# A change to a kernel

A Trainium2 kernel in Tile for eight cores. Each change is traced through the code before it is run; then its result is given, and at the end why.

## The inputs

From the reference program:

~~~python
kernel_name = 'mk_conv_seq_d1_conv_nhwc64_3f3014'
_drawn_inputs = setup_float32
def setup_float32(seed: int = 0):
    np.random.seed(seed)
    _w = jnp.asarray
    def _rec_inputs():
        import jax
        import jax.numpy as jnp
        _gk = jax.random.key(0)
        x = -8.161e-05 + 0.9999 * jax.random.normal(jax.random.fold_in(_gk, 1), (8, 512, 207, 64), jnp.float32)
        return x
    x = _rec_inputs()
    def _L0_conv_setup():
        import jax, jax.numpy as jnp
        import numpy as np
        from jax import lax
        _DEC_LO = np.array([-0.010597401784997278, 0.032883011666982945, 0.030841381835986965, -0.18703481171888114, -0.02798376941698385, 0.6308807679295904, 0.7148465705525415, 0.23037781330885523], dtype=np.float32)
        _DEC_HI = np.array([-0.23037781330885523, 0.7148465705525415, -0.6308807679295904, -0.02798376941698385, 0.18703481171888114, 0.030841381835986965, -0.032883011666982945, -0.010597401784997278], dtype=np.float32)
        _L = 8
        _LEVEL = 3
        _ANA_K = jnp.asarray(np.stack([_DEC_LO[::-1].copy(), _DEC_HI[::-1].copy()]))[:, None, :]
        _SYN_K = jnp.asarray(np.stack([_DEC_LO, _DEC_HI]))[None, :, :]
        def _dwt(sig):
            out = lax.conv_general_dilated(sig[:, None, :], _ANA_K, (2,), [(_L - 2, _L - 1)], dimension_numbers=('NCH', 'OIH', 'NCH'))
            return (out[:, 0], out[:, 1])
        def _idwt(ca, cd):
            lhs = jnp.stack([ca, cd], axis=1)
            out = lax.conv_general_dilated(lhs, _SYN_K, (1,), [(1, 1)], lhs_dilation=(2,), dimension_numbers=('NCH', 'OIH', 'NCH'))
            return out[:, 0]
        key = jax.random.key(0)
        ks = jax.random.split(key, 4)
        B, T, N, D = (8, 512, 207, 64)
        x = jax.random.normal(ks[0], (B, T, N, D), dtype=jnp.float32)
        component_weights = jax.random.normal(ks[1], (_LEVEL + 1, 1, 1, D, 1), dtype=jnp.float32) * 0.2
        proj_w = jax.random.normal(ks[2], (D, D), dtype=jnp.float32) * (1.0 / np.sqrt(D).astype(np.float32))
        proj_b = jax.random.normal(ks[3], (D,), dtype=jnp.float32) * 0.01
        return {'x': x, 'component_weights': component_weights, 'proj_w': proj_w, 'proj_b': proj_b}
    _L0_conv_all = _L0_conv_setup()
    _L0_conv_in = {k: v for k, v in _L0_conv_all.items() if k in ('component_weights', 'proj_w', 'proj_b', )}
    del _L0_conv_all
    return {
        "x": x,
        "L0_conv_component_weights": _L0_conv_in["component_weights"],
        "L0_conv_proj_w": _L0_conv_in["proj_w"],
        "L0_conv_proj_b": _L0_conv_in["proj_b"],
    }
def setup_float32(seed=0):
    import zlib
    import numpy as np
    out = dict(_drawn_inputs(seed))
    spreads = {}
    factors = {'L0_conv_proj_b': 4.73}
    for name, (base, spread) in spreads.items():
        noise = np.random.default_rng([zlib.crc32(name.encode()), seed]).standard_normal(out[name].shape)
        drawn = base * np.exp(spread * noise) if base else spread * noise
        out[name] = jnp.asarray(drawn.astype(out[name].dtype))
    for name, factor in factors.items():
        out[name] = (out[name] * factor).astype(out[name].dtype)
    return out
def setup_inputs():
    return {k: jnp.asarray(v).astype(jnp.bfloat16) for k, v in setup_float32(0).items()}
~~~

## The kernel

This version passes the check below.

~~~python
import numpy as np
import ml_dtypes
from concourse import mybir
import concourse.bass as bass
from concourse.libnrt import (
    PhysicalAddress,
    get_dma_mask_from_physical,
    logical_to_physical_core_id,
)
T, N, D, B = 512, 207, 64, 8
NC = 107
KT = 5
WIDTHS = (14, 14, 27, 52)
PAIRS = [(0, 0), (1, 0), (1, 1), (2, 1), (2, 2), (3, 2), (3, 3), (4, 3)]
BIAS_PAIRS = {(0, 0), (2, 1), (2, 2), (4, 3)}
G = 8
CW = G * D
N0 = 32
NB0 = 26
NS = 4
WORKERS = 7
ORDER = (1, 4, 5, 2, 3, 6, 7)
OPENING = [
    ("own", 0), (0, 1), (0, 4), (0, 2), (0, 5), (0, 3), (0, 6), (1, 1), (0, 7), (1, 4), (1, 5), (1, 2), ("own", 1),
    (1, 3), (1, 6), (1, 7), (2, 1), (2, 4), (2, 2), (2, 5), ("own", 2), (2, 3), (2, 6), (3, 1), (2, 7), (3, 4), (3, 5),
    ("own", 3), (3, 2), (3, 3), (3, 6), (3, 7),
]
def input_shard_spec():
    return {}
def _analysis(filt, n):
    m = (n + 13 - 8) // 2 + 1
    a = np.zeros((m, n))
    k = filt[::-1]
    for i in range(m):
        for j in range(8):
            t = 2 * i - 6 + j
            if 0 <= t < n:
                a[i, t] = k[j]
    return a
def _matrices():
    lo = np.array([-0.010597401784997278, 0.032883011666982945, 0.030841381835986965, -0.18703481171888114,
                   -0.02798376941698385, 0.6308807679295904, 0.7148465705525415, 0.23037781330885523], np.float32).astype(np.float64)
    hi = np.array([-0.23037781330885523, 0.7148465705525415, -0.6308807679295904, -0.02798376941698385,
                   0.18703481171888114, 0.030841381835986965, -0.032883011666982945, -0.010597401784997278], np.float32).astype(np.float64)
    l1, h1 = _analysis(lo, T), _analysis(hi, T)
    l2, h2 = _analysis(lo, l1.shape[0]), _analysis(hi, l1.shape[0])
    l3, h3 = _analysis(lo, l2.shape[0]), _analysis(hi, l2.shape[0])
    bands = [l3 @ l2 @ l1, h3 @ l2 @ l1, h2 @ l1, h1]
    a = np.zeros((KT, NC, T))
    off = 0
    for band, w in zip(bands, WIDTHS):
        for k, rows in enumerate(np.array_split(np.arange(band.shape[0]), KT)):
            a[k, off:off + len(rows)] = band[rows]
        off += w
    for k in range(KT):
        for j in range(4):
            assert (k, j) in PAIRS or not a[k, :, j * 128:(j + 1) * 128].any()
    ana = np.zeros((128, len(PAIRS), NC), np.float32)
    syn = np.zeros((NC + 1, len(PAIRS), 128), np.float32)
    for p, (k, j) in enumerate(PAIRS):
        blk = a[k, :, j * 128:(j + 1) * 128]
        ana[:, p, :] = blk.T
        syn[:NC, p, :] = blk
        if (k, j) in BIAS_PAIRS:
            syn[NC, p, :] = 1.0
    return ana.astype(ml_dtypes.bfloat16), syn.astype(ml_dtypes.bfloat16)
def _onehot():
    e = np.zeros((128, KT * NC), np.float32)
    for k in range(KT):
        off = k * NC
        for i, w in enumerate(WIDTHS):
            e[i, off:off + w] = 1.0
            off += w
    return e
def _spans(total, first):
    out, at = [], 0
    while at < total:
        g = first.pop(0) if first else G
        start = min(at, total - g)
        out.append((start, g, at - start))
        at = start + g
    return out
def _worker_chunks():
    return [(True, *c) for c in _spans(NB0, [4, 6])] + [(False, *c) for c in _spans(N, [])]
def _start(core):
    return core * 207 // 8
def _units(chunks):
    return [(0, (0, 1)), (0, (2, 3))] + [(c, (0, 1, 2, 3)) for c in range(1, len(chunks))]
def kernel(tc, ins, outs):
    nc = tc.nc
    bf, f32 = mybir.dt.bfloat16, mybir.dt.float32
    x, out = ins["x"], outs[0]
    cw, pw, pb = (ins["L0_conv_" + k][:] for k in ("component_weights", "proj_w", "proj_b"))
    ana_np, syn_np = _matrices()
    b16 = ml_dtypes.bfloat16
    ana_d = nc.inline_tensor(ana_np, name="ana_c")
    syn_d = nc.inline_tensor(syn_np, name="syn_c")
    misc_d = nc.inline_tensor(np.concatenate([np.eye(128), _onehot()], 1).astype(b16), name="misc_c")
    chunks = _worker_chunks()
    FIRST = sum(c[0] for c in chunks)
    units = _units(chunks)
    R = len(units)
    with (
        tc.sbuf_pool(name="const", bufs=1) as const,
        tc.sbuf_pool(name="slots", bufs=1) as slotp,
        tc.sbuf_pool(name="xin", bufs=6) as xp,
        tc.sbuf_pool(name="ct", bufs=2) as ctp,
        tc.sbuf_pool(name="yout", bufs=4) as yp,
        tc.psum_pool(name="ps1", bufs=2) as ps1p,
        tc.psum_pool(name="ps1b", bufs=1) as ps1bp,
        tc.psum_pool(name="ps2", bufs=2) as ps2p,
        tc.psum_pool(name="ps2b", bufs=1) as ps2bp,
        tc.psum_pool(name="ps3", bufs=2) as ps3p,
    ):
        ana = const.tile([128, len(PAIRS), NC], bf, name="ana")
        syn = const.tile([NC + 1, len(PAIRS), 128], bf, name="syn")
        misc = const.tile([128, 128 + KT * NC], bf, name="misc")
        eye, onehot = misc[:, :128], misc[0:4, 128:]
        pws = const.tile([64, 2, 64], bf, name="pws")
        cws = const.tile([4, 2, 64], bf, name="cws")
        zz = const.tile([128, CW], bf, name="zz")
        zz2 = const.tile([128, 8], bf, name="zz2")
        pblk = const.tile([128, 128], bf, name="pblk")
        scale = const.tile([128, KT, NC], f32, name="scale")
        cps = const.tile([NC + 1, 2, KT, CW], bf, name="cps")
        slots = [[slotp.tile([128, 4 * CW], bf, name=f"slot{w}_{s}") for s in range(NS)] for w in range(WORKERS)]
        with tc.manual_schedule():
            nc.vector.memset(zz[:], 0.0)
            warm = ps3p.tile([128, CW], f32, name="ps3")
            for i in range(8):
                nc.tensor.matmul(warm[:], lhsT=zz[:, :128], rhs=zz[:], start=True, stop=True)
            nc.scalar.dma_start(out=cws[:], in_=cw.rearrange("l a b d c -> (l a b) (d c)").unsqueeze(1).to_broadcast([4, 2, 64]))
            nc.scalar.dma_start(out=misc[:], in_=misc_d[:])
            nc.scalar.dma_start(out=ana[:], in_=ana_d[:])
            nc.scalar.dma_start(out=pws[:], in_=pw.unsqueeze(1).to_broadcast([64, 2, 64]))
            nc.scalar.dma_start(out=syn[:], in_=syn_d[:])
            pid = nc.partition_id()
            nc.gpsimd.dma_start(
                out=cps[NC:NC + 1, :, :, :].rearrange("p b k (g d) -> p (b k g) d", g=G),
                in_=pb.rearrange("(o d) -> o d", o=1).unsqueeze(1).to_broadcast([1, 2 * KT * G, D]),
            )
            nc.scalar.copy(zz2[:], zz[:, :8])
            nc.vector.memset(pblk[:], 0.0)
            sa = ps1p.tile([128, 4 * NC], f32, name="a1")
            sb = ps1bp.tile([128, NC], f32, name="b1")
            cw2 = cws[:].rearrange("p a d -> p (a d)")
            nc.tensor.matmul(sa[:], lhsT=cw2, rhs=onehot[:, :4 * NC], start=True, stop=True)
            nc.tensor.matmul(sb[:], lhsT=cw2, rhs=onehot[:, 4 * NC:], start=True, stop=True)
            nc.vector.tensor_copy(scale[:, 0:4, :], sa[:].rearrange("p (k c) -> p k c", k=4))
            nc.vector.tensor_copy(scale[:, 4, :], sb[:])
            pst = ps2p.tile([128, 64], f32, name="a2")
            nc.tensor.matmul(pst[:], lhsT=pws[:].rearrange("p a d -> p (a d)"), rhs=eye[0:64, 0:64], start=True, stop=True)
            nc.vector.tensor_copy(pblk[0:64, 0:64], pst[0:64, :])
            nc.vector.tensor_copy(pblk[64:128, 64:128], pst[64:128, :])
        count = [0]
        class Chunk:
            def __init__(self, xt, yflat, n):
                self.xt, self.cols, self.gs = xt, n * D, n // 2
                self.y = yflat.rearrange("p (j c) -> p j c", j=4)
                self.cp = cps[:, count[0] % 2]
                count[0] += 1
                self.ct = ctp.tile([128, 4, KT, NC], bf, name="ct")
                self.b1 = self.b2 = None
            def analyse(self, g):
                if self.b1 is None:
                    self.b1 = ps1bp.tile([128, 4, NC], f32, name="b1")
                a1 = ps1p.tile([128, 4, NC], f32, name="a1")
                for p, (k, j) in enumerate(PAIRS):
                    first = p == 0 or PAIRS[p - 1][0] != k
                    last = p == len(PAIRS) - 1 or PAIRS[p + 1][0] != k
                    dst = a1[:, k, :] if k < 4 else self.b1[:, g, :]
                    nc.tensor.matmul(dst, lhsT=self.xt[:, j, g * 128:(g + 1) * 128], rhs=ana[:, p, :], start=first, stop=last)
                nc.vector.tensor_tensor(out=self.ct[:, g, 0:4, :], in0=a1[:], in1=scale[:, 0:4, :], op=mybir.AluOpType.mult)
                nc.vector.tensor_tensor(out=self.ct[:, g, 4, :], in0=self.b1[:, g, :], in1=scale[:, 4, :], op=mybir.AluOpType.mult)
            def project(self, g):
                if self.b2 is None:
                    self.b2 = ps2bp.tile([NC, 4, 128], f32, name="b2")
                a2 = ps2p.tile([NC, 4, 128], f32, name="a2")
                for k in range(KT):
                    dst = a2[:, k, :] if k < 4 else self.b2[:, g, :]
                    nc.tensor.matmul(dst, lhsT=self.ct[:, g, k, :], rhs=pblk[:], start=True, stop=True)
                nc.scalar.copy(self.cp[0:NC, 0:4, g * 128:(g + 1) * 128], a2[:])
                if g == self.gs - 1:
                    nc.scalar.copy(self.cp[0:NC, 4, :self.cols].rearrange("p (g c) -> p g c", g=self.gs), self.b2[:, :self.gs, :])
            def synthesise(self):
                out = []
                for j in range(4):
                    a3 = ps3p.tile([128, CW], f32, name="ps3")
                    a3 = a3[:, :self.cols]
                    nc.tensor.matmul(a3, lhsT=eye, rhs=self.xt[:, j, :self.cols], start=True, stop=False)
                    mine = [p for p in range(len(PAIRS)) if PAIRS[p][1] == j]
                    for p in mine:
                        nc.tensor.matmul(a3, lhsT=syn[:, p, :], rhs=self.cp[:, PAIRS[p][0], :self.cols], start=False, stop=p == mine[-1])
                    out.append(nc.scalar.copy(self.y[:, j, :], a3) if j % 2 else nc.vector.tensor_copy(self.y[:, j, :], a3))
                return out
        def compute(xt, yflat, n):
            ch = Chunk(xt, yflat, n)
            for g in range(ch.gs):
                ch.analyse(g)
                ch.project(g)
            return ch.synthesise()
        def store(eng, b, n0, end, src, c0, js=(0, 1, 2, 3), n=None):
            n = n or end
            eng.dma_start(
                out=out[b, js[0] * 128:(js[-1] + 1) * 128, n0 + c0:n0 + end, :].rearrange("(j p) n d -> p j (n d)", p=128),
                in_=src.rearrange("p (j c) -> p j c", j=len(js))[:, :, c0 * D:end * D],
            )
        def load_chunk(c, after=None):
            b0, n0, n, _ = chunks[c]
            if b0:
                src = x[0, :, bass.ds(start + n0, n), :]
            else:
                src = x[bass.ds(pid, 1), :, n0:n0 + n, :].rearrange("o t n d -> (o t) n d")
            xt = xp.tile([128, 4, CW], bf, name="xt")
            load = nc.sync.dma_start(out=xt[:, :, :n * D], in_=src.rearrange("(j p) n d -> p j (n d)", p=128))
            if after is not None:
                for ins in after:
                    tc.add_manual_dep(load.ins, ins.ins.name, mybir.DependencyInfo(mybir.DependencyClass.Sync, mybir.DependencyReason.DATA),
                                      reason="keep the queue free for the sends")
            return xt
        start = (pid * 207) // 8
        xts = [load_chunk(c) for c in range(FIRST)]
        ys = [const.tile([128, 4 * chunks[c][2] * D], bf, name=f"y{c}") for c in range(FIRST)]
        done = []
        with tc.manual_schedule(engines={mybir.EngineType.PE, mybir.EngineType.Activation, mybir.EngineType.DVE}):
            chs = [Chunk(xts[0], ys[0][:], chunks[0][2])]
            chs[0].analyse(0)
            chs[0].analyse(1)
            for c in range(FIRST):
                ch = chs[c]
                for g in range(ch.gs):
                    if g >= 2:
                        ch.analyse(g)
                    ch.project(g)
                if c + 1 < FIRST:
                    chs.append(Chunk(xts[c + 1], ys[c + 1][:], chunks[c + 1][2]))
                    chs[-1].analyse(0)
                    chs[-1].analyse(1)
                done.append(ch.synthesise())
        nsem = WORKERS * NS + NS + 1
        with tc.collective(
            replica_groups=[list(range(8))],
            shared_outs=[s[:] for ws in slots for s in ws],
            sems=nsem,
        ) as cc:
            recv = [[cc.sems[w * NS + s] for s in range(NS)] for w in range(WORKERS)]
            credit = cc.sems[WORKERS * NS:WORKERS * NS + NS]
            hello = cc.sems[WORKERS * NS + NS]
            def rank_of(arm):
                return arm.logical % 8
            def phys_of(arm, rank):
                return logical_to_physical_core_id(arm.logical - arm.logical % 8 + rank, arm.node_id_4)
            engines_of = {w: (16 if w < 4 else 8) for w in range(1, 8)}
            with tc.If(pid == 0, preferred_fallthrough_block=False) as cmp, tc.manual_schedule(engines={mybir.EngineType.SP, mybir.EngineType.Pool}):
                def own(c):
                    _, n0, n, c0 = chunks[c]
                    last = c == FIRST - 1
                    store(nc.sync, 0, n0, n - (NB0 - _start(1) if last else 0), ys[c][:, :4 * n * D], c0, n=n)
                def take(i, w):
                    c, js = units[i]
                    b0, n0, n, c0 = chunks[c]
                    slot = slots[w - 1][i % NS]
                    cc.wait_inc(recv[w - 1][i % NS], engines_of[w], acquire=[slot[:]])
                    store(nc.sync, 0 if b0 else w, (_start(w) if b0 else 0) + n0, n, slot[:, :len(js) * n * D], c0, js)
                def credits(i):
                    if i + NS < R:
                        for arm in tc.SwitchCoreId([mybir.EngineType.Pool]):
                            if rank_of(arm) == 0:
                                for w in ORDER:
                                    pa = PhysicalAddress.from_phys(phys_of(arm, w), node_id=arm.node_id_4)
                                    mask = get_dma_mask_from_physical(arm.pa.phys, phys_of(arm, w))
                                    cc.remote_sem_update(credit[i % NS], pid=pa.pnc, routing_id=pa.rid,
                                                         dma_engine_mask=1 << (mask.bit_length() - 1),
                                                         release=[slots[w - 1][i % NS][:]])
                for step in OPENING:
                    own(step[1]) if step[0] == "own" else take(*step)
                for i in range(R):
                    if i >= NS:
                        for w in ORDER:
                            take(i, w)
                    credits(i)
                cc.wait_inc(hello, WORKERS, block_collective=True)
            with cmp.Else():
                for arm in tc.SwitchCoreId([mybir.EngineType.Pool]):
                    if rank_of(arm):
                        dst = phys_of(arm, 0)
                        pa = PhysicalAddress.from_phys(dst, node_id=arm.node_id_4)
                        mask = get_dma_mask_from_physical(arm.pa.phys, dst)
                        cc.remote_sem_update(hello, pid=pa.pnc, routing_id=pa.rid, dma_engine_mask=1 << (mask.bit_length() - 1))
                ahead = 3
                i = 0
                for c, (b0, n0, n, c0) in enumerate(chunks):
                    if c < FIRST:
                        y = ys[c]
                    else:
                        y = yp.tile([128, 4 * CW], bf, name="y")
                        done.append(compute(xts[c], y[:, :4 * n * D], n))
                    if FIRST <= c + ahead < len(chunks):
                        xts.append(load_chunk(c + ahead, done[c]))
                    while i < R and units[i][0] == c:
                        js = units[i][1]
                        s = i % NS
                        if i >= NS:
                            cc.wait_inc(credit[s], 1, block_collective=True)
                        for arm in tc.SwitchCoreId([mybir.EngineType.Pool]):
                            r = rank_of(arm)
                            if r:
                                dst = phys_of(arm, 0)
                                pa = PhysicalAddress.from_phys(dst, node_id=arm.node_id_4)
                                cc.remote_dma(slots[r - 1][s][:, :len(js) * n * D], y[:, js[0] * n * D:(js[-1] + 1) * n * D],
                                              remote_sem=recv[r - 1][s], pid=pa.pnc, routing_id=pa.rid,
                                              dma_engine_mask=get_dma_mask_from_physical(arm.pa.phys, dst))
                        i += 1
~~~

## The check

Each version is built for the chip and then run in the instruction-level simulator with its race detector on. The run must end, and the outputs must be finite and agree with the reference within bounds. A version can fail by a data race, a semaphore race, a deadlock, NaN or inf, wrong values, a read of memory that it has not written, or a refusal by the build. The simulator fills memory that was never written with NaN and refuses most reads of bytes that still belong to an earlier tile. Tile gives a tile its slot at its first write; tiles of one tag take their slots in the order in which the code first writes them, while other ready work may be reordered; a deadlock over slots is found when the kernel is built.

## Change 1, to the kernel above

~~~diff
--- before.py
+++ after.py
@@ -21,7 +21,8 @@
 WORKERS = 7
 ORDER = (1, 4, 5, 2, 3, 6, 7)
 OPENING = [
-    ("own", 0), (0, 1), (0, 4), (0, 2), (0, 5), (0, 3), (0, 6), (1, 1), (0, 7), (1, 4), (1, 5), (1, 2), ("own", 1),
+    ("own", 0, (0, 1)), (0, 1), ("own", 0, (2, 3)), (0, 4), (0, 2), (0, 5), (0, 3), (0, 6), (1, 1), (0, 7), (1, 4), (1, 5),
+    (1, 2), ("own", 1),
     (1, 3), (1, 6), (1, 7), (2, 1), (2, 4), (2, 2), (2, 5), ("own", 2), (2, 3), (2, 6), (3, 1), (2, 7), (3, 4), (3, 5),
     ("own", 3), (3, 2), (3, 3), (3, 6), (3, 7),
 ]
@@ -127,7 +128,7 @@
         with tc.manual_schedule():
             nc.vector.memset(zz[:], 0.0)
             warm = ps3p.tile([128, CW], f32, name="ps3")
-            for i in range(8):
+            for _ in range(6):
                 nc.tensor.matmul(warm[:], lhsT=zz[:, :128], rhs=zz[:], start=True, stop=True)
             nc.scalar.dma_start(out=cws[:], in_=cw.rearrange("l a b d c -> (l a b) (d c)").unsqueeze(1).to_broadcast([4, 2, 64]))
             nc.scalar.dma_start(out=misc[:], in_=misc_d[:])
@@ -146,6 +147,8 @@
             cw2 = cws[:].rearrange("p a d -> p (a d)")
             nc.tensor.matmul(sa[:], lhsT=cw2, rhs=onehot[:, :4 * NC], start=True, stop=True)
             nc.tensor.matmul(sb[:], lhsT=cw2, rhs=onehot[:, 4 * NC:], start=True, stop=True)
+            for _ in range(2):
+                nc.tensor.matmul(warm[:], lhsT=zz[:, :128], rhs=zz[:], start=True, stop=True)
             nc.vector.tensor_copy(scale[:, 0:4, :], sa[:].rearrange("p (k c) -> p k c", k=4))
             nc.vector.tensor_copy(scale[:, 4, :], sb[:])
             pst = ps2p.tile([128, 64], f32, name="a2")
@@ -159,19 +162,26 @@
                 self.y = yflat.rearrange("p (j c) -> p j c", j=4)
                 self.cp = cps[:, count[0] % 2]
                 count[0] += 1
-                self.ct = ctp.tile([128, 4, KT, NC], bf, name="ct")
-                self.b1 = self.b2 = None
-            def analyse(self, g):
-                if self.b1 is None:
+                self.ct = None
+                self.a1, self.b1, self.b2 = {}, None, None
+            def analyse(self, g, part):
+                if part == 0:
+                    self.a1[g] = ps1p.tile([128, 4, NC], f32, name="a1")
+                elif self.b1 is None:
                     self.b1 = ps1bp.tile([128, 4, NC], f32, name="b1")
-                a1 = ps1p.tile([128, 4, NC], f32, name="a1")
                 for p, (k, j) in enumerate(PAIRS):
-                    first = p == 0 or PAIRS[p - 1][0] != k
-                    last = p == len(PAIRS) - 1 or PAIRS[p + 1][0] != k
-                    dst = a1[:, k, :] if k < 4 else self.b1[:, g, :]
-                    nc.tensor.matmul(dst, lhsT=self.xt[:, j, g * 128:(g + 1) * 128], rhs=ana[:, p, :], start=first, stop=last)
-                nc.vector.tensor_tensor(out=self.ct[:, g, 0:4, :], in0=a1[:], in1=scale[:, 0:4, :], op=mybir.AluOpType.mult)
-                nc.vector.tensor_tensor(out=self.ct[:, g, 4, :], in0=self.b1[:, g, :], in1=scale[:, 4, :], op=mybir.AluOpType.mult)
+                    if (k == 4) == part:
+                        first = p == 0 or PAIRS[p - 1][0] != k
+                        last = p == len(PAIRS) - 1 or PAIRS[p + 1][0] != k
+                        dst = self.b1[:, g, :] if part else self.a1[g][:, k, :]
+                        nc.tensor.matmul(dst, lhsT=self.xt[:, j, g * 128:(g + 1) * 128], rhs=ana[:, p, :], start=first, stop=last)
+            def weigh(self, g, part):
+                if self.ct is None:
+                    self.ct = ctp.tile([128, 4, KT, NC], bf, name="ct")
+                if part == 0:
+                    nc.vector.tensor_tensor(out=self.ct[:, g, 0:4, :], in0=self.a1[g][:], in1=scale[:, 0:4, :], op=mybir.AluOpType.mult)
+                else:
+                    nc.vector.tensor_tensor(out=self.ct[:, g, 4, :], in0=self.b1[:, g, :], in1=scale[:, 4, :], op=mybir.AluOpType.mult)
             def project(self, g):
                 if self.b2 is None:
                     self.b2 = ps2bp.tile([NC, 4, 128], f32, name="b2")
@@ -196,7 +206,9 @@
         def compute(xt, yflat, n):
             ch = Chunk(xt, yflat, n)
             for g in range(ch.gs):
-                ch.analyse(g)
+                for part in range(2):
+                    ch.analyse(g, part)
+                    ch.weigh(g, part)
                 ch.project(g)
             return ch.synthesise()
         def store(eng, b, n0, end, src, c0, js=(0, 1, 2, 3), n=None):
@@ -223,19 +235,27 @@
         ys = [const.tile([128, 4 * chunks[c][2] * D], bf, name=f"y{c}") for c in range(FIRST)]
         done = []
         with tc.manual_schedule(engines={mybir.EngineType.PE, mybir.EngineType.Activation, mybir.EngineType.DVE}):
-            chs = [Chunk(xts[0], ys[0][:], chunks[0][2])]
-            chs[0].analyse(0)
-            chs[0].analyse(1)
-            for c in range(FIRST):
-                ch = chs[c]
+            chs = [Chunk(xts[c], ys[c][:], chunks[c][2]) for c in range(FIRST)]
+            def begin(ch):
+                ch.analyse(0, 0)
+                ch.analyse(0, 1)
+                ch.analyse(1, 0)
+                ch.weigh(0, 0)
+                ch.weigh(0, 1)
+                ch.weigh(1, 0)
+            begin(chs[0])
+            for c, ch in enumerate(chs):
                 for g in range(ch.gs):
-                    if g >= 2:
-                        ch.analyse(g)
+                    if g + 2 < ch.gs:
+                        ch.analyse(g + 2, 0)
+                    if g + 1 < ch.gs:
+                        ch.analyse(g + 1, 1)
+                        ch.weigh(g + 1, 1)
+                    if g + 2 < ch.gs:
+                        ch.weigh(g + 2, 0)
                     ch.project(g)
                 if c + 1 < FIRST:
-                    chs.append(Chunk(xts[c + 1], ys[c + 1][:], chunks[c + 1][2]))
-                    chs[-1].analyse(0)
-                    chs[-1].analyse(1)
+                    begin(chs[c + 1])
                 done.append(ch.synthesise())
         nsem = WORKERS * NS + NS + 1
         with tc.collective(
@@ -252,10 +272,11 @@
                 return logical_to_physical_core_id(arm.logical - arm.logical % 8 + rank, arm.node_id_4)
             engines_of = {w: (16 if w < 4 else 8) for w in range(1, 8)}
             with tc.If(pid == 0, preferred_fallthrough_block=False) as cmp, tc.manual_schedule(engines={mybir.EngineType.SP, mybir.EngineType.Pool}):
-                def own(c):
+                def own(c, js=(0, 1, 2, 3)):
                     _, n0, n, c0 = chunks[c]
                     last = c == FIRST - 1
-                    store(nc.sync, 0, n0, n - (NB0 - _start(1) if last else 0), ys[c][:, :4 * n * D], c0, n=n)
+                    src = ys[c][:, js[0] * n * D:(js[-1] + 1) * n * D]
+                    store(nc.sync, 0, n0, n - (NB0 - _start(1) if last else 0), src, c0, js, n=n)
                 def take(i, w):
                     c, js = units[i]
                     b0, n0, n, c0 = chunks[c]
@@ -273,7 +294,7 @@
                                                          dma_engine_mask=1 << (mask.bit_length() - 1),
                                                          release=[slots[w - 1][i % NS][:]])
                 for step in OPENING:
-                    own(step[1]) if step[0] == "own" else take(*step)
+                    own(*step[1:]) if step[0] == "own" else take(*step)
                 for i in range(R):
                     if i >= NS:
                         for w in ORDER:
~~~

### Trace

1. The hunks in order:
 - `OPENING`: `("own", 0)` becomes `("own", 0, (0, 1))` and `("own", 0, (2, 3))`, with `(0, 1)` between them.
 - Warm-up: 8 matmuls into `warm` (tag `ps3`) become 6, and 2 more come after the matmuls into `sa` and `sb`.
 - `Chunk`: `ct` becomes lazy, and the `a1` tiles are kept in `self.a1`. `analyse` is split into part 0 (`a1`, k<4) and part 1 (`b1`, k=4). `weigh` takes over the two DVE multiplies.
 - `compute`: loops over two parts, then projects.
 - Opening pipeline: all `Chunk` objects are built first, `begin` is added, and the order is skewed by one and two groups.
 - `own`: gains `js` and slices `ys[c]`. The step loop passes `*step[1:]`.

2. Chunk sizes. `_spans(26, [4, 6])` gives (0,4,0), (4,6,0), (10,8,0), (18,8,0), so FIRST is 4, `gs` is 2, 3, 4, 4, and every `c0` is 0. `units` maps unit 0 to chunk 0 with js (0,1), unit 1 to chunk 0 with (2,3), and units 2, 3, 4 to chunks 1, 2, 3.

3. Warm-up. Does the later write to `warm` hit memory already handed on? `warm` is the first `ps3` tile, and the next is the first `a3` in `synthesise`, emitted far later. `ps3` has two slots. The two late matmuls use the same `zz`, memset on DVE and never rewritten, and `start=True, stop=True`. `warm` sits in its own bank, so their `first_mm` clears no bits of `sa` or `sb`, and the DVE copies of `sa`/`sb` meet no PE write in their banks. The tile has no reader, and its values reach no output. Closed.

4. Split `analyse`: are all pairs issued once, with right flags? `(k == 4) == part` compares a bool with 0 or 1. Part 0 takes p=0..6, part 1 only p=7, pair (4,3). `first` and `last` look at the full `PAIRS` list: p=6 is (3,3), its successor has k=4, so `stop` is true; p=7 has predecessor k=3, so start and stop are both true. In `a1` the groups k=0,1,2,3 run one after another within the bank, so no open group is cleared by another's `first_mm`. In `b1`, each g is a single finished matmul; `first_mm` clears bits and not data, as the Trainium skill's PSUM page states, so `b1[:, 0]` keeps its value while `b1[:, 1]` is written. Closed.

5. PSUM collision on `b1`: `analyse(g+1, 1)` writes the bank that `weigh(g, 1)` reads. Both go through one tile `self.b1`, and Tile serialises two engines on one bank of a tensor. `weigh(g, 1)` is emitted earlier in every case: for g=0 in `begin`, for g=1 in trip 0 ahead of `analyse(2, 1)` in trip 1. `a1` tiles are 4*107*4 = 1712 bytes, one bank each. Bank total is 2+1+2+1+2 = 8, unchanged.

6. Slots of `a1` (two). Chunk 2, gs=4:
 - `begin`: PE a(0,0), a(0,1), a(1,0); DVE w(0,0), w(0,1), w(1,0).
 - g=0: PE a(2,0), a(1,1); DVE w(1,1), w(2,0); then `project(0)`.
 - g=1: PE a(3,0), a(2,1); DVE w(2,1), w(3,0); `project(1)`.
 - g=2: PE a(3,1); DVE w(3,1); `project(2)`.
 - g=3: `project(3)`.
 
 Could a(2,0) wait for a slot that only a later instruction frees? It needs a1(0) released by w(0,0), emitted in `begin` and dependent on a(0,0). a(3,0) needs w(1,0), also from `begin`. w(2,0) needs a(2,0), ahead of it on PE. No cycle with PE and DVE fixed to this order.

7. Does `project` read a `ct` part not yet written? `project(g)` reads `self.ct[:, g, k, :]` for k=0..4. g=0 has both weighs in `begin`. g=1 has w(1,0) in `begin` and w(1,1) in trip 0. g=2 has w(2,0) in trip 0, w(2,1) in trip 1. g=3 has w(3,0) in trip 1, w(3,1) in trip 2. For gs=2, trip 0 does only a(1,1), w(1,1) and `project(0)`. For gs=3, trip 0 does a(2,0) and trip 1 does a(2,1). All groups complete before use.

8. Chunk boundary. `begin(chs[c + 1])` is emitted after all projects of c and before its `synthesise`.
 - `b1` (one slot): the last read of chunk c's `b1` is w(gs-1,1) in trip gs-2, earlier on DVE, so a(0,1) of the next chunk can get the slot.
 - The first chunk's `b1` replaces `sb`, whose reader `tensor_copy(scale[:, 4, :], sb[:])` comes earlier; `sa` frees its `a1` slot likewise.
 - `ct` (two slots): w(0,0) of chunk c+1 needs the tile of c-1 free; its projects are past.
 - `ps3`: `synthesise` copies on DVE come after w(1,0) of the next chunk, which needs only PE work already ahead of the synthesis matmuls.
 
 No wait points forward.

9. `cps` halves: with all constructors early, does `count` still alternate? Chunks 0..3 get halves 0,1,0,1, and `compute` continues from 4, the same numbers as before. `project` of chunk 2 writes half 0 after `synthesise` of chunk 0 is emitted in trip 0, so the read-before-write dependence is recorded. The constructor issues no instruction; its `yflat` and `xt` are the same tiles as earlier.

10. `compute` in the Else branch: `analyse(g,0)`, `weigh(g,0)`, `analyse(g,1)`, `weigh(g,1)`, `project(g)`. First `weigh` creates `ct`, before any read. First writes are in code order a1, ct, b1, a2, b2, with one `a1` in need at a time; even if the scheduler runs a(1,0) ahead, two slots serve it. A chunk's `b1` is held until w(gs-1,1), which depends on nothing that waits for the next `b1`. `synthesise` still returns four instructions for `done`. Closed.

11. Half stores. `own(0, (0, 1))` has n=4: `src = ys[0][:, 0:512]`; `(2, 3)` gives `[:, 512:1024]`. The tile is 4*4*64 = 1024 wide, and `self.y` lays it out as j-major with 256 columns, so the halves are j=0,1 and j=2,3. `store` gets `js` in its seventh position and `n=n` by keyword; output rows are 0:256 and 256:512, and `j=len(js)` is 2. Other calls use the default js, giving `[:, 0:4*n*D]`, the old slice. Chunk 3 still ends at n-1 = 7, since `NB0 - _start(1)` is 1. No write overlaps worker 1, which starts at 25.

12. SP order: the second half now follows the wait in `take(0, 1)`. That wait needs worker 1's first send, which needs no credit (i<NS) and nothing from core 0's second store. Step tuples: `step[0] == "own"` passes either `(0, (0, 1))` or `(1,)`; takes still cover each (i, w) for i=0..3 exactly once, so receive semaphore counts match. `("own", 0, (2, 3))` reads y copies that Tile orders through the tile. No credit or release line moved.

13. Weighing: no fault emerged. The riskiest new access is a(g+2,0) waiting for an `a1` slot that only a later DVE instruction frees; `weigh(0, 0)` and `weigh(1, 0)` in `begin` close it on every trip. The remaining doubt is only in builder details not printed. The forecast is a pass.

Verdict before the run: it passes the check (chance of passing: 94 in 100).

### Result

The version passed the check.

## Why change 1 passed

A near version was refused by the build:

~~~text
ValueError: Not enough space for pool "ps3" with 4 kb per partition, max_allocated=0 in MemoryType.PSUM. There was 1 banks left
Pool allocated at kernel.py:139
~~~

From that version to this one (the hunks that bear on the fault; one other is left out):

~~~diff
--- before.py
+++ after.py
@@ -109,5 +109,5 @@
         tc.sbuf_pool(name="yout", bufs=4) as yp,
         tc.psum_pool(name="ps1", bufs=2) as ps1p,
-        tc.psum_pool(name="ps1b", bufs=2) as ps1bp,
+        tc.psum_pool(name="ps1b", bufs=1) as ps1bp,
         tc.psum_pool(name="ps2", bufs=2) as ps2p,
         tc.psum_pool(name="ps2b", bufs=1) as ps2bp,
@@ -164,17 +164,23 @@
                 count[0] += 1
                 self.ct = None
-                self.b2 = None
-            def analyse(self, g):
-                b1 = ps1bp.tile([128, NC], f32, name="b1")
-                a1 = ps1p.tile([128, 4, NC], f32, name="a1")
+                self.a1, self.b1, self.b2 = {}, None, None
+            def analyse(self, g, part):
+                if part == 0:
+                    self.a1[g] = ps1p.tile([128, 4, NC], f32, name="a1")
+                elif self.b1 is None:
+                    self.b1 = ps1bp.tile([128, 4, NC], f32, name="b1")
                 for p, (k, j) in enumerate(PAIRS):
-                    first = p == 0 or PAIRS[p - 1][0] != k
-                    last = p == len(PAIRS) - 1 or PAIRS[p + 1][0] != k
-                    dst = a1[:, k, :] if k < 4 else b1[:]
-                    nc.tensor.matmul(dst, lhsT=self.xt[:, j, g * 128:(g + 1) * 128], rhs=ana[:, p, :], start=first, stop=last)
+                    if (k == 4) == part:
+                        first = p == 0 or PAIRS[p - 1][0] != k
+                        last = p == len(PAIRS) - 1 or PAIRS[p + 1][0] != k
+                        dst = self.b1[:, g, :] if part else self.a1[g][:, k, :]
+                        nc.tensor.matmul(dst, lhsT=self.xt[:, j, g * 128:(g + 1) * 128], rhs=ana[:, p, :], start=first, stop=last)
+            def weigh(self, g, part):
                 if self.ct is None:
                     self.ct = ctp.tile([128, 4, KT, NC], bf, name="ct")
-                nc.vector.tensor_tensor(out=self.ct[:, g, 0:4, :], in0=a1[:], in1=scale[:, 0:4, :], op=mybir.AluOpType.mult)
-                nc.vector.tensor_tensor(out=self.ct[:, g, 4, :], in0=b1[:], in1=scale[:, 4, :], op=mybir.AluOpType.mult)
+                if part == 0:
+                    nc.vector.tensor_tensor(out=self.ct[:, g, 0:4, :], in0=self.a1[g][:], in1=scale[:, 0:4, :], op=mybir.AluOpType.mult)
+                else:
+                    nc.vector.tensor_tensor(out=self.ct[:, g, 4, :], in0=self.b1[:, g, :], in1=scale[:, 4, :], op=mybir.AluOpType.mult)
             def project(self, g):
                 if self.b2 is None:
@@ -229,19 +237,24 @@
         with tc.manual_schedule(engines={mybir.EngineType.PE, mybir.EngineType.Activation, mybir.EngineType.DVE}):
             chs = [Chunk(xts[c], ys[c][:], chunks[c][2]) for c in range(FIRST)]
-            ahead = [(ch, g) for ch in chs for g in range(ch.gs)]
-            def analyse_next():
-                if ahead:
-                    ch, g = ahead.pop(0)
-                    ch.analyse(g)
-            analyse_next()
-            for ch in chs:
+            def begin(ch):
+                ch.analyse(0, 0)
+                ch.analyse(0, 1)
+                ch.analyse(1, 0)
+                ch.weigh(0, 0)
+                ch.weigh(0, 1)
+                ch.weigh(1, 0)
+            begin(chs[0])
+            for c, ch in enumerate(chs):
                 for g in range(ch.gs):
-                    if g:
-                        analyse_next()
-                    elif ch is chs[0]:
-                        analyse_next()
-                        analyse_next()
+                    if g + 2 < ch.gs:
+                        ch.analyse(g + 2, 0)
+                    if g + 1 < ch.gs:
+                        ch.analyse(g + 1, 1)
+                        ch.weigh(g + 1, 1)
+                    if g + 2 < ch.gs:
+                        ch.weigh(g + 2, 0)
                     ch.project(g)
-                analyse_next()
+                if c + 1 < FIRST:
+                    begin(chs[c + 1])
                 done.append(ch.synthesise())
         nsem = WORKERS * NS + NS + 1
~~~

The tightest place is PSUM. The pools take `ps1` 2, `ps1b` 1, `ps2` 2, `ps2b` 1 and `ps3` 2 banks, which is all 8 (PSUM skill page).

The near version gave `ps1b` two slots. That made 2+2+2+1 = 7 before `ps3`, which needs 4 KiB, two banks. The message reports "There was 1 banks left". The deciding rule is in the message together with the skill page's bank count; the line that keeps it is `tc.psum_pool(name="ps1b", bufs=1)`.

With one slot, this version's skewed analysis shares a single `b1` per chunk. `self.b1 = ps1bp.tile([128, 4, NC], ...)` is 4*107*4 = 1712 bytes, within one 2048-byte bank. Each `b1[:, g, :]` is one finished matmul, and a later `first_mm` clears bits and not data.

The order also holds. `weigh(g, 1)` stands before the PE's `analyse(g + 1, 1)` needs the bank, and the chunk's last `weigh(gs - 1, 1)` stands before `begin(chs[c + 1])`, which takes the slot anew. `begin` issues `weigh(0, 0)` before `analyse(2, 0)` asks for a third `a1`. The near version was refused at allocation, so its own order was not run.

The trace in hindsight. The forecast was right. Step 5 recounted the banks as "2+1+2+1+2 = 8, unchanged", and steps 5 and 8 closed the order that the one `b1` slot requires; steps 6 and 7 did the same for `a1` and `ct`.

Step 8's "its projects are past" holds: at `begin` of chunk c+1 every project of chunk c-1 has been issued, so its `ct` slot can be freed.



Step 13 left "builder details not printed" open; the pass settles that the build accepts this order and these slots. Behaviour on a chip is not run.

To carry over. When a change staggers work across PSUM tiles, add the banks of every pool against 8, then check that each one-slot tile's last read is issued before the next tile's first write on engines held in program order.
